# A change to a kernel

A Trainium2 kernel in raw Bass. Each change is traced through the code before it is run; then its result is given, and at the end why.

## The inputs

From the reference program:

~~~python
kernel_name = 'mk_prb_d1_jaxref_r8_9ae71d'
_drawn_inputs = setup_inputs
def setup_inputs(seed: int=0):
    np.random.seed(seed)
    _w = jnp.asarray
    def _L0_attn_setup():
        import jax, jax.numpy as jnp
        import numpy as np
        IN_DIM = 128
        OUT_DIM = 128
        key = jax.random.key(seed)
        ks = jax.random.split(key, 7)
        B, S = (4, 256)
        x = jax.random.normal(ks[0], (B, S, IN_DIM), dtype=jnp.float32)
        s = 1.0 / np.sqrt(IN_DIM)
        Wk = jax.random.uniform(ks[1], (OUT_DIM, IN_DIM), minval=-s, maxval=s, dtype=jnp.float32)
        Wq = jax.random.uniform(ks[2], (OUT_DIM, IN_DIM), minval=-s, maxval=s, dtype=jnp.float32)
        Wv = jax.random.uniform(ks[3], (OUT_DIM, IN_DIM), minval=-s, maxval=s, dtype=jnp.float32)
        bk = jax.random.uniform(ks[4], (OUT_DIM,), minval=-s, maxval=s, dtype=jnp.float32)
        bq = jax.random.uniform(ks[5], (OUT_DIM,), minval=-s, maxval=s, dtype=jnp.float32)
        bv = jax.random.uniform(ks[6], (OUT_DIM,), minval=-s, maxval=s, dtype=jnp.float32)
        return {'x': x, 'Wk': Wk, 'bk': bk, 'Wq': Wq, 'bq': bq, 'Wv': Wv, 'bv': bv}
    _L0_attn_in = _L0_attn_setup()
    def _L0_ffn_setup():
        import jax, jax.numpy as jnp
        import numpy as np
        D_MODEL = 128
        D_HIDDEN = 512
        NUM_BANKS = 16
        NUM_SELECTED = 2
        key = jax.random.key(seed)
        ks = jax.random.split(key, 7)
        s = 0.02
        return {'tensor': jax.random.normal(ks[0], (4, 128, D_MODEL), dtype=jnp.float32), 'Wr': jax.random.normal(ks[1], (D_MODEL, NUM_BANKS), dtype=jnp.float32) * s, 'br': jnp.zeros((NUM_BANKS,), dtype=jnp.float32), 'W1': jax.random.normal(ks[2], (NUM_BANKS, D_MODEL, D_HIDDEN), dtype=jnp.float32) * s, 'b1': jnp.zeros((NUM_BANKS, D_HIDDEN), dtype=jnp.float32), 'W2': jax.random.normal(ks[3], (NUM_BANKS, D_HIDDEN, D_MODEL), dtype=jnp.float32) * s, 'b2': jnp.zeros((NUM_BANKS, D_MODEL), dtype=jnp.float32)}
    _L0_ffn_in = _L0_ffn_setup()
    _d = {'L0_attn_x': _L0_attn_in['x'], 'L0_attn_Wk': _L0_attn_in['Wk'], 'L0_attn_bk': _L0_attn_in['bk'], 'L0_attn_Wq': _L0_attn_in['Wq'], 'L0_attn_bq': _L0_attn_in['bq'], 'L0_attn_Wv': _L0_attn_in['Wv'], 'L0_attn_bv': _L0_attn_in['bv'], 'L0_ffn_Wr': _L0_ffn_in['Wr'], 'L0_ffn_br': _L0_ffn_in['br'], 'L0_ffn_W1': _L0_ffn_in['W1'], 'L0_ffn_b1': _L0_ffn_in['b1'], 'L0_ffn_W2': _L0_ffn_in['W2'], 'L0_ffn_b2': _L0_ffn_in['b2']}
    _x0 = _d['L0_attn_x']
    _d['L0_attn_x'] = jax.random.normal(jax.random.fold_in(jax.random.key(seed), 1), (2, 1024, 128), dtype=_x0.dtype)
    del _x0
    return _d
def setup_inputs(seed=0):
    import zlib
    import numpy as np
    out = dict(_drawn_inputs(seed))
    spreads = {'L0_ffn_br': (0.0, 0.617), 'L0_ffn_b1': (0.0, 0.8), 'L0_ffn_b2': (0.0, 0.621)}
    factors = {'L0_attn_bk': 64.0,
     'L0_attn_bq': 30.672,
     'L0_ffn_Wr': 3.811,
     'L0_ffn_W1': 7.095,
     'L0_ffn_W2': 5.466,
     'L0_attn_Wq': 3.09}
    for name, (base, spread) in spreads.items():
        noise = np.random.default_rng([zlib.crc32(name.encode()), seed]).standard_normal(out[name].shape)
        drawn = base * np.exp(spread * noise) if base else spread * noise
        out[name] = jnp.asarray(drawn.astype(out[name].dtype))
    for name, factor in factors.items():
        out[name] = (out[name] * factor).astype(out[name].dtype)
    return out
~~~

## The kernel

This version passes the check below. Parts that the changes do not touch are left out, as marked.

~~~python
from contextlib import ExitStack
import concourse.bass as bass
from concourse import mybir
ALU = mybir.AluOpType
ACT = mybir.ActivationFunctionType
AX = mybir.AxisListType
F32 = mybir.dt.float32
F16 = mybir.dt.float16
I32 = mybir.dt.int32
P = 128
HUGE = 3.0e38
def attention_and_top2_experts(nc, x, Wk, bk, Wq, bq, Wv, bv, Wr, br, W1, b1, W2, b2, out):
    B, S, D = x.shape
    E = Wr.shape[1]
    HID = W1.shape[2]
    K = 2
    NT = B * S // P
    TB = S // P
    NCH = HID // P
    TILES = K * NT + E - 1
    EPS = 1e-5
    SCALE = float(D) ** -0.5
    G = 4
    NG = NT // G
    assert D == P and HID == NCH * P
    ROW = 2 * D + 4
    W1_HI, W1_LO, KIT_AT = 0, HID, 2 * HID
    W2_HI, W2_LO, SEL, B2F = 0, HID, 2 * HID, (2 * HID + P) // 2
    CF = B2F + D
    KIT = 2 * (CF + 1)
    EW = KIT_AT + KIT
    RAW = 6
    WG = 2
    NST, NHB, NYB = 6, 3, 4
# ... lines 35 to 41 stand in the diff
    with ExitStack() as ctx:
        def sb(name, shape, dt):
            return ctx.enter_context(nc.sbuf_tensor(name, shape, dt))
        def sem(name):
            return ctx.enter_context(nc.semaphore(name))
        xin = sb("xin", [P, NT, D], F32)
        xn = sb("xn", [P, NT, D], F32)
# ... lines 49 to 51 left out
        v = sb("v", [P, NT, D], F32)
        wts = sb("wts", [P, E, EW], F16)
        raw = sb("raw", [P, RAW, 2, HID], F32)
        probsT = sb("probsT", [P, 2, G * P], F32)
        wr = sb("wr", [P, E], F32)
        brb = sb("brb", [P, E], F32)
        bqk = sb("bqk", [P, 2], F32)
        bvb = sb("bvb", [P, D], F32)
        b1rows = sb("b1rows", [P, HID], F32)
        b1parts = sb("b1parts", [P, HID], F16)
# ... lines 62 to 66 left out
        ident = sb("ident", [P, P], F32)
        ident16 = sb("ident16", [P, P], F16)
        causal = sb("causal", [P, P], F32)
        before = sb("before", [P, P], F16)
        ones16 = sb("ones16", [P, P], F16)
        ones = sb("ones", [P, P], F32)
        tileno = sb("tileno", [P, TILES + 1], F32)
        scratch_i = sb("scratch_i", [P, TILES + 1], I32)
# ... lines 75 to 82 left out
        posi = sb("posi", [P, K, NT], I32)
        posr = sb("posr", [P, K, NT], I32)
        slotrow = sb("slotrow", [P, K, NT], I32)
        cnt = sb("cnt", [P, E], I32)
        ntile = sb("ntile", [P, E], I32)
        ntilef = sb("ntilef", [P, E], F32)
        cum = sb("cum", [P, E], F32)
        start = sb("start", [P, E], F32)
        expertf = sb("expertf", [1, TILES + 1], F32)
# ... lines 92 to 105 stand in the diff
        rsum = sb("rsum", [P, NT], F32)
        rinv = sb("rinv", [P, NT], F32)
# ... lines 108 to 110 left out
        stage_w, hid_w, xslot_w, ybuf_w = NST * KIT, NHB * 2 * HID, 3 * 2 * D, NYB * 2 * D
# ... lines 112 to 122 left out
        wqkv = early(3 * D).rearrange("p (n d) -> p n d", n=3)
        wqkvT = early(3 * D).rearrange("p (n d) -> p n d", n=3)
        b1cols = early(E * NCH).rearrange("p (e c) -> p e c", e=E)
        b1sq = early(E * NCH).rearrange("p (e c) -> p e c", e=E)
# ... lines 127 to 133 left out
        pairs = raw[:, 0:4, :, :].rearrange("p r w h -> p (r w h)").rearrange(
            "p (t k d) -> p t k d", k=K, d=D)
        slots_i = slot_space[:, :].bitcast(I32).rearrange(
            "p (t c) -> p t c", t=TILES)
        rows_i = slot_space[:, 0:K * NT * ROW].bitcast(I32).rearrange(
            "p (k t c) -> p k t c", k=K, t=NT)
        wts_f = wts[:, :, :].rearrange("p e c -> p (e c)").bitcast(F32).rearrange("p (e c) -> p e c", e=E)
        stage_f = space[:, 0:stage_w].bitcast(F32).rearrange(
            "p (s c) -> p s c", s=NST)
        wts_i = wts[:, :, :].rearrange("p e c -> p (e c)").bitcast(I32).rearrange("p (e c) -> p e c", e=E)
        stage_i = space[:, 0:stage_w].bitcast(I32).rearrange("p (s c) -> p s c", s=NST)
        pS = [ctx.enter_context(nc.psum_tensor(f"pS{n}", [P, 1024], F32)) for n in range(2)]
        pT = [ctx.enter_context(nc.psum_tensor(f"pT{n}", [P, 512], F32)) for n in range(2)]
        pO = [ctx.enter_context(nc.psum_tensor(f"pO{n}", [P, 512], F32)) for n in range(2)]
# ... lines 148 to 153 stand in the diff
        blank_sent = sem("blank_sent")
        rows_sent = sem("rows_sent")
        slots_in = [sem(f"slots_in{n}") for n in range(NXG)]
# ... lines 157 to 162 left out
        consts = sem("consts")
# ... lines 164 to 183 left out
        xbv_done = sem("xbv_done")
        sq_done = sem("sq_done")
# ... lines 186 to 193 stand in the diff
        exp_done = sem("exp_done")
        pt_done = sem("pt_done")
# ... lines 196 to 198 left out
        o_read = sem("o_read")
        xs_done = sem("xs_done")
        xs_copied = sem("xs_copied")
        l1_done = sem("l1_done")
        hi_done = sem("hi_done")
        lo_done = sem("lo_done")
# ... lines 205 to 213 left out
        def high_part(e):
            return wts[:, e, 0:4 * HID].rearrange("p (w a h) -> p w a h", w=2, a=2)[:, :, 0, :]
        def low_part(e):
            return wts[:, e, 0:4 * HID].rearrange("p (w a h) -> p w a h", w=2, a=2)[:, :, 1, :]
# ... lines 218 to 233 stand in the diff
                r = 2 * n % RAW
# ... lines 235 to 247 stand in the diff
                sp.dma_start(slots[:, a:z, :], slots_v[:, a:z, :]).then_inc(slots_in[n], 16)
            sp.wait_ge(expert_done, 1)
            sp.wait_ge(wlo_done, E)
            sp.wait_ge(b2_in, 16)
            for j in range(TILES):
                e = nc.s_assert_within(
                    sp.value_load(expert[0:1, j:j + 1]), 0, E - 1,
                    skip_runtime_bounds_check_because="a count of experts, held to E - 1 by a min")
                if j >= NST:
                    sp.wait_ge(y_done, j - NST + 1)
                sp.dma_start(stage_i[:, j % NST, :],
                             wts_i[:, bass.ds(e, 1), KIT_AT // 2:EW // 2].rearrange("p a c -> p (a c)")).then_inc(staged[j % NST], 16)
            for n in range(NYB):
                sp.wait_ge(y_sent[n], 16 * len(range(n, TILES, NYB)))
            for n in range(NYL):
                sp.dma_start(pairs[:, TYL * n:TYL * n + TYL, :, :],
                             pairs_v[:, TYL * n:TYL * n + TYL, :, :]).then_inc(pairs_in[n], 16)
            for n in range(NYL):
                sp.wait_ge(res_done, n + 1)
                sp.dma_start(out_v[:, TYL * n:TYL * n + TYL, :], xin[:, TYL * n:TYL * n + TYL, :]).then_inc(out_sent, 16)
            sp.wait_ge(out_sent, 16 * NYL)
        @block.gpsimd
        def _(pool):
            made = [0]
            def step(ins):
                made[0] += 1
                ins.then_inc(pool_step, 1)
                pool.wait_ge(pool_step, made[0])
            pool.memset(epsc[:, :], EPS)
# ... lines 277 to 282 stand in the diff
            pool.memset(before[:, :], 1.0)
            for e in range(E):
                pool.memset(rev[:, e, :], float(E - e))
# ... lines 286 to 288 left out
            step(pool.memset(ones[:, :], 1.0))
            pool.affine_select(out=before[:, :], in_=before[:, :], compare_op=ALU.is_gt, fill=0.0,
                               base=0, pattern=[[1, P]], channel_multiplier=-1)
            for k in range(K):
                pool.iota(rows_i[:, k, :, D:D + 2], pattern=[[K * P, NT], [0, 2]], base=k, channel_multiplier=K)
            pool.memset(causal[:, :], 0.0)
            step(pool.iota(scratch_i[:, :], pattern=[[1, TILES + 1]], base=0, channel_multiplier=0))
            pool.tensor_copy(tileno[:, :], scratch_i[:, :])
            pool.affine_select(out=causal[:, :], in_=causal[:, :], compare_op=ALU.is_ge, fill=-HUGE,
# ... lines 298 to 313 stand in the diff
            for t in range(NT):
# ... lines 315 to 320 stand in the diff
                pool.wait_ge(y_done, j + 1)
                pool.indirect_dma_start(pairs_dram, bass.IndirectOffsetOnAxis(ap=slots_i[:, j, D:D + 1], axis=0),
                                        ybuf[:, j % NYB, :], None, bounds_check=NT * P * K - 1,
# ... lines 324 to 339 stand in the diff
                nc.scalar.activation(std[:, G * g:G * g + G], mv[:, G * g:G * g + G, 1], ACT.Sqrt,
                                     bias=epsc[:, :]).then_inc(std_done, 1)
            def xT_copy(g):
                act.wait_ge(xT_done, g + 1)
                nc.scalar.copy(xT[:, G * P * g:G * P * (g + 1)], pT[g % 2][:, :]).then_inc(xT_copied, 1)
            def rows_hi(g):
                act.wait_ge(xn_done, g + 1)
                nc.scalar.copy(rows[:, 0, G * g:G * g + G, 0:D], xn[:, G * g:G * g + G, :]).then_inc(hi_rows, 1)
            for g in range(NG):
# ... lines 349 to 352 left out
            xT_copy(NG - 1)
            rows_hi(NG - 1)
            def squares(e):
# ... lines 356 to 364 stand in the diff
                    nc.scalar.activation(to[:, G * P * g:G * P * (g + 1)], pA(3 * g + n), ACT.Identity,
                                         bias=bqk[:, n:n + 1]).then_inc(proj_copied, 1)
# ... lines 367 to 382 stand in the diff
                if t >= 2:
                    act.wait_ge(pt_done, groups_until(t - 1))
                nc.scalar.activation(probs[:, t % 2, 0:n], pS[t % 2][:, 0:n], ACT.Exp, bias=negm[:, t:t + 1],
                                     scale=SCALE, accum_out=rsum[:, t:t + 1]).then_inc(exp_done, 1)
            def probsT_copy(t):
                u = groups_until(t)
                n = min(t % TB + 1, G) * P
                act.wait_ge(pt_done, u + 1)
# ... lines 391 to 403 stand in the diff
                    act.wait_ge(l1_done, j - 2)
                nc.scalar.copy(xslot[:, j % 3, :], pT[j % 2][:, :].bitcast(F16)[:, 0:2 * D]).then_inc(xs_copied, 1)
# ... lines 406 to 415 left out
        def _(dve):
            made = [0]
            def step(ins):
                made[0] += 1
                ins.then_inc(dve_step, 1)
                dve.wait_ge(dve_step, made[0])
            def moments(g):
                dve.wait_ge(x_in[g], 16)
                for t in range(G * g, G * g + G):
                    ins = dve.bn_stats(stats[:, t, :], xin[:, t, :])
                step(ins)
                for t in range(G * g, G * g + G):
                    ins = dve.bn_aggr(mv[:, t, :], stats[:, t, :])
                ins.then_inc(var_done, 1)
            def normalise(g):
                dve.wait_ge(std_done, g + 1)
                step(dve.reciprocal(rstd[:, G * g:G * g + G], std[:, G * g:G * g + G]))
                for t in range(G * g, G * g + G):
                    ins = dve.tensor_scalar(xn[:, t, :], xin[:, t, :], mv[:, t, 0:1], rstd[:, t:t + 1],
                                            ALU.subtract, ALU.mult)
                ins.then_inc(xn_done, 1)
            def rows_lo(g):
                dve.wait_ge(hi_rows, g + 1)
                step(dve.tensor_tensor(rows[:, 0, G * g:G * g + G, D:2 * D], xn[:, G * g:G * g + G, :],
# ... lines 440 to 445 stand in the diff
                    moments(g + 1)
                normalise(g)
# ... lines 448 to 454 stand in the diff
                return a[:, :, None].broadcast_to([P, E, NT])
            def over_experts(a):
                return a[:, None, :].broadcast_to([P, E, NT])
            def by_token(a):
                return a.rearrange("p e t -> p t e")
            step(dve.tensor_tensor(lg[:, :, :], pO[0][:, 0:NT * E].rearrange("p (t e) -> p e t", e=E),
                                   over_tiles(brb[:, :]), ALU.add))
            step(dve.tensor_reduce(best[:, 0, :], by_token(lg[:, :, :]), AX.X, ALU.max))
            for k, logits in enumerate((lg, lg2)):
                step(dve.tensor_tensor(hit[:, :, :], logits[:, :, :], over_experts(best[:, k, :]), ALU.is_equal))
                step(dve.tensor_tensor(hit[:, :, :], hit[:, :, :], rev[:, :, :], ALU.mult))
                step(dve.tensor_reduce(pick[:, :], by_token(hit[:, :, :]), AX.X, ALU.max))
                step(dve.tensor_tensor(oh[:, k, :, :], rev[:, :, :], over_experts(pick[:, :]), ALU.is_equal))
                if k == 0:
                    step(dve.scalar_tensor_tensor(out=lg2[:, :, :], in0=oh[:, 0, :, :], scalar=-HUGE,
                                                  in1=lg[:, :, :], op0=ALU.mult, op1=ALU.add))
                    step(dve.tensor_reduce(best[:, 1, :], by_token(lg2[:, :, :]), AX.X, ALU.max))
# ... lines 472 to 477 stand in the diff
            def flat(a):
                return a.rearrange("p e t -> p (e t)")
            step(dve.tensor_tensor_scan(flat(incl[:, :, :]), flat(keep[:, :, :]), total, 0.0, ALU.mult, ALU.add))
            step(dve.tensor_tensor(flat(pos[:, :, :]), flat(incl[:, :, :]), total, ALU.subtract))
            step(dve.tensor_tensor(flat(pos[:, :, :]), flat(pos[:, :, :]), rank, ALU.add))
            step(dve.tensor_scalar(cnt[:, :], incl[:, :, NT - 1], float(P - 1), None, ALU.add))
            step(dve.tensor_scalar(ntile[:, :], cnt[:, :], P.bit_length() - 1, None, ALU.logical_shift_right))
            step(dve.tensor_copy(ntilef[:, :], ntile[:, :]))
            step(dve.tensor_tensor_scan(cum[:, :], ones[:, 0:E], ntilef[:, :], 0.0, ALU.mult, ALU.add))
            step(dve.tensor_tensor(start[:, :], cum[:, :], ntilef[:, :], ALU.subtract))
            step(dve.scalar_tensor_tensor(out=pos[:, :, :], in0=over_tiles(start[:, :]), scalar=float(P),
                                          in1=pos[:, :, :], op0=ALU.mult, op1=ALU.add))
            for k in range(K):
                step(dve.tensor_tensor(hit[:, :, :], oh[:, k, :, :], pos[:, :, :], ALU.mult))
                step(dve.tensor_reduce(posk[:, k, :], by_token(hit[:, :, :]), AX.X, ALU.add))
            step(dve.tensor_copy(posi[:, :, :], posk[:, :, :]))
            dve.tensor_scalar(posr[:, :, :], posi[:, :, :], P.bit_length() - 1, None, ALU.logical_shift_right)
            step(dve.tensor_scalar(posi[:, :, :], posi[:, :, :], P - 1, None, ALU.bitwise_and))
            dve.scalar_tensor_tensor(out=slotrow[:, :, :], in0=posi[:, :, :], scalar=float(TILES),
                                     in1=posr[:, :, :], op0=ALU.mult, op1=ALU.add).then_inc(slotrow_done, 1)
            step(dve.tensor_tensor(past[:, :, :], cum[0:1, None, :].broadcast_to([1, TILES + 1, E]),
                                   tileno[0:1, :, None].broadcast_to([1, TILES + 1, E]), ALU.is_le))
            step(dve.tensor_reduce(expertf[:, :], past[:, :, :], AX.X, ALU.add))
            dve.tensor_scalar(expert[:, :], expertf[:, :], float(E - 1), None, ALU.min).then_inc(expert_done, 1)
            dve.wait_ge(ex_done, 1)
# ... lines 503 to 526 stand in the diff
            def row_max(t):
                i = t % TB
                sc = pS[t % 2]
                dve.wait_ge(s_done, t + 1)
                if i:
                    step(dve.tensor_reduce(m0[:, t:t + 1], sc[:, 0:i * P], AX.X, ALU.max))
                step(dve.tensor_tensor_reduce(out=sc[:, i * P:(i + 1) * P], in0=sc[:, i * P:(i + 1) * P],
                                              in1=causal[:, :], scale=1.0, scalar=m0[:, t:t + 1] if i else -HUGE,
                                              op0=ALU.add, op1=ALU.max, accum_out=m1[:, t:t + 1]))
                dve.tensor_scalar(negm[:, t:t + 1], m1[:, t:t + 1], -SCALE, None, ALU.mult).then_inc(max_done, 1)
            def probsT_copy(t):
                if t % TB + 1 > G:
                    n = (t % TB + 1 - G) * P
# ... lines 540 to 542 left out
                    dve.tensor_copy(probsT[:, 1, 0:n], pT[1][:, 0:n]).then_inc(pt_dve, 1)
            def attended(t):
# ... lines 545 to 580 stand in the diff
                if j >= NYB:
                    dve.wait_ge(y_sent[j % NYB], 16 * (j // NYB))
                dve.scalar_tensor_tensor(out=ybuf[:, j % NYB, :], in0=pO[j % 2][:, 0:D],
                                         scalar=stage_f[:, j % NST, CF:CF + 1],
                                         in1=stage_f[:, j % NST, B2F:B2F + D],
                                         op0=ALU.mult, op1=ALU.add).then_inc(y_done, 1)
            for j in range(TILES):
                dve.wait_ge(hi_done, j + 1)
                dve.scalar_tensor_tensor(out=hid[:, j % NHB, 1, :], in0=pA(j), scalar=0.0,
                                         in1=hid[:, j % NHB, 0, :], op0=ALU.max,
                                         op1=ALU.subtract).then_inc(lo_done, 1)
# ... lines 592 to 595 left out
            for n in range(NYL):
                dve.wait_ge(pairs_in[n], 16)
                for k in range(K):
                    for t in range(TYL * n, TYL * n + TYL):
                        ins = dve.scalar_tensor_tensor(out=xin[:, t, :], in0=pairs[:, t, k, :],
                                                       scalar=gate[:, k, t:t + 1], in1=xin[:, t, :],
                                                       op0=ALU.mult, op1=ALU.add)
                    if k == 0:
                        step(ins)
                ins.then_inc(res_done, 1)
# ... lines 606 to 611 stand in the diff
                    pe.wait_ge(xT_copied, g - 1)
                for i in range(G):
                    ins = pe.transpose(pT[g % 2][:, i * P:(i + 1) * P], xn[:, G * g + i, :], ident[:, :])
                ins.then_inc(xT_done, 1)
            def router(g):
                pe.wait_ge(xT_copied, g + 1)
                for t in range(G * g, G * g + G):
                    ins = pe.matmul(pO[0][:, t * E:(t + 1) * E], xT[:, t * P:(t + 1) * P], wr[:, :],
                                    start=True, stop=True)
                ins.then_inc(logits_done, 1)
# ... lines 622 to 635 stand in the diff
                    if 3 * g + n >= 4:
                        pe.wait_ge(proj_copied, 3 * g + n - 3)
                    if n < 2:
                        ins = pe.matmul(pA(3 * g + n), wqkvT[:, n, :], xT[:, cols], start=True, stop=True)
                    else:
                        for i in range(G):
                            t = G * g + i
# ... lines 643 to 651 stand in the diff
                              stop=True).then_inc(ranks_done, 1)
            def scores(t):
                n = (t % TB + 1) * P
                if t >= 2:
                    pe.wait_ge(exp_done, t - 1)
                if t == 0:
                    pe.wait_ge(proj_copied, 3 * NG)
                at = t // TB * S
                for a in range(0, n, 512):
                    z = min(a + 512, n)
                    ins = pe.matmul(pS[t % 2][:, a:z], qT[:, t * P:(t + 1) * P], kT[:, at + a:at + z],
                                    start=True, stop=True)
                ins.then_inc(s_done, 1)
            def probs_transposes(t):
                pe.wait_ge(exp_done, t + 1)
                if t >= 1:
                    pe.wait_ge(pt_act, t)
                    second = sum(u % TB + 1 > G for u in range(t))
                    if second:
                        pe.wait_ge(pt_dve, second)
                for a in range(0, t % TB + 1, G):
                    for j in range(a, min(a + G, t % TB + 1)):
                        ins = pe.transpose(pT[a // G][:, (j - a) * P:(j - a + 1) * P],
                                           probs[:, t % 2, j * P:(j + 1) * P], ident[:, :])
                    ins.then_inc(pt_done, 1)
            def attend(t):
                i = t % TB
# ... lines 679 to 716 stand in the diff
                pe.transpose(to[:, D:2 * D], slots[:, j, D:2 * D], ident16[:, :]).then_inc(xs_done, 1)
            def expert_of(j):
# ... lines 719 to 721 left out
            def result(r, c):
                s = stage[:, r % NST, :]
                y = pO[r % 2][:, 0:D]
# ... lines 725 to 729 left out
            def result_waits(r):
                pe.wait_ge(lo_done, r + 1)
                if r >= 2:
                    pe.wait_ge(y_done, r - 1)
# ... lines 734 to 741 stand in the diff
                    pe.matmul(bank[:, c * P:(c + 1) * P], b1parts[:, c:HID:NCH],
                              stage[:, j % NST, SEL:SEL + P], start=(c == 0), stop=False, skip_group_check=True)
                after = None
                for c in range(NCH):
# ... lines 746 to 750 left out
                    ins = pe.matmul(to, w_lo, x_hi, start=False, stop=(c == NCH - 1), skip_group_check=True)
# ... lines 752 to 760 left out
                ins.then_inc(l1_done, 1)
# ... lines 762 to 768 left out
            pe.wait_ge(b1_done, 1)
            pe.wait_ge(o_read, NT)
# ... lines 771 to 797 left out
~~~

## The check

Each version is built for the chip and then run in the instruction-level simulator with its race detector on. The run must end, and the outputs must be finite and agree with the reference within bounds. A version can fail by a data race, a semaphore race, a deadlock, NaN or inf, wrong values, a read of memory that it has not written, or a refusal by the build. The simulator fills memory that was never written with NaN and refuses most reads of bytes that still belong to an earlier tile.

## Change 1, to the kernel above

~~~diff
--- before.py
+++ after.py
@@ -35,7 +35,6 @@
     XG = 12
     NXG = -(-TILES // XG)
     NYL = 4
-    LEAD = 4
     TYL = NT // NYL
     slots_dram = nc.dram_tensor("slots_dram", (P * TILES, ROW), F16).ap()
     pairs_dram = nc.dram_tensor("pairs_dram", (NT * P * K, D), F32).ap()
@@ -92,14 +91,13 @@
         expert = sb("expert", [1, TILES + 1], I32)
         sumsq = sb("sumsq", [P, E], F32)
         b1sum = sb("b1sum", [P, E], F32)
-        nrm = sb("nrm", [P, E], F32)
         expo = sb("expo", [P, E], I32)
         expo2 = sb("expo2", [P, E], I32)
         pw = sb("pw", [P, E], I32)
-        inv = sb("inv", [P, E], F32)
         wscale = sb("wscale", [P, E], F32)
         b1s = sb("b1s", [P, 1], F32)
         b1tmp = sb("b1tmp", [P, E], F32)
+        diag = sb("diag", [P, E], F32)
         m0 = sb("m0", [P, NT], F32)
         m1 = sb("m1", [P, NT], F32)
         negm = sb("negm", [P, NT], F32)
@@ -148,6 +146,9 @@
         def pA(n):
             return pS[n % 4 // 2][:, 512 * (n % 2):512 * (n % 2) + 512]
         x_in = [sem(f"x_in{g}") for g in range(NG)]
+        router_in = sem("router_in")
+        proj_in = sem("proj_in")
+        b1cols_in = sem("b1cols_in")
         bias_in = sem("bias_in")
         b2_in = sem("b2_in")
         w_in = [sem(f"w_in{n}") for n in range(E // 2)]
@@ -186,8 +187,11 @@
         b1sum_done = sem("b1sum_done")
         sums_done = sem("sums_done")
         scale_done = sem("scale_done")
-        whi_done = sem("whi_done")
+        whi_act = sem("whi_act")
+        whi_pool = sem("whi_pool")
         wlo_done = sem("wlo_done")
+        b1s_done = sem("b1s_done")
+        b1hi_done = sem("b1hi_done")
         b1_done = sem("b1_done")
         s_done = sem("s_done")
         max_done = sem("max_done")
@@ -218,16 +222,28 @@
         block = ctx.enter_context(nc.Block())
         def groups_until(t):
             return sum(-(-(u % TB + 1) // G) for u in range(t))
-        def high_at(t):
-            return range(0, 3) if t == 0 else range(t + 2, t + 3) if t + 2 < E else range(0)
-        def low_at(t):
-            return range(0, 2) if t == 0 else range(t + 1, t + 2) if t + 1 < E else range(0)
-        def scales_at(t):
-            return [g for g in range(LEAD // WG, E // WG) if WG * g + WG - 1 - LEAD == t]
+        SQUARES = {4: (6, 7), 5: (8, 9), 6: (10,), 7: (11,), 8: (12, 13), 10: (14, 15)}
+        SCALES = {-1: (0, 1, 2), 5: (3,), 6: (4,), 8: (5,), 9: (6,), 11: (7,)}
+        HIGH = {0: (2, 3), 1: (4, 5), 5: (6,), 6: (7, 8), 7: (9,), 8: (10, 11)}
+        LOW = {0: (0,), 1: (1, 2), 2: (3, 4), 3: (5,), 6: (6, 7), 7: (8,), 8: (9, 10), 9: (11,), 10: (12,),
+               11: (13,), 12: (14,), 13: (15,)}
+        POOL_HIGH = (0, 1, 12, 13, 14, 15)
+        def sums_bank(g):
+            return pO[[t for t in SCALES if g in SCALES[t]][0] % 2]
         @block.sync
         def _(sp):
-            for g in range(NG):
+            def load_x(g):
                 sp.dma_start(xin[:, G * g:G * g + G, :], x_v[:, G * g:G * g + G, :]).then_inc(x_in[g], 16)
+            load_x(0)
+            load_x(1)
+            sp.dma_start(wr[:, :], Wr).then_inc(router_in, 16)
+            load_x(2)
+            sp.dma_start(brb[:, :], br.rearrange("(a e) -> a e", a=1).broadcast_to([P, E])).then_inc(router_in, 16)
+            load_x(3)
+            for n, w in enumerate((Wq, Wk, Wv)):
+                sp.dma_start(wqkv[:, n, :], w).then_inc(proj_in, 16)
+            sp.dma_start(bqk[:, 0:1], bq.rearrange("(p a) -> p a", a=1)).then_inc(proj_in, 16)
+            sp.dma_start(bqk[:, 1:2], bk.rearrange("(p a) -> p a", a=1)).then_inc(proj_in, 16)
             def load_weights(n):
                 if 2 * n >= RAW:
                     sp.wait_ge(wlo_done, 2 * n - RAW + 2)
@@ -235,13 +251,18 @@
                 sp.dma_start(raw[:, r:r + 2, 0, :], w1_v[:, 2 * n:2 * n + 2, :]).then_inc(w_in[n], 16)
                 sp.dma_start(raw[:, r:r + 2, 1, :], w2_v[:, 2 * n:2 * n + 2, :]).then_inc(w_in[n], 16)
             load_weights(0)
+            sp.dma_start(b1cols[:, :, :], b1.rearrange("e (p c) -> p e c", p=P)).then_inc(b1cols_in, 16)
+            load_weights(1)
+            load_weights(2)
+            sp.dma_start(bvb[:, :], bv.rearrange("(a d) -> a d", a=1).broadcast_to([P, D])).then_inc(bias_in, 16)
             sp.wait_ge(blank_made, 1)
+            for at in (0, 32):
+                sp.dma_start(b1rows[at:at + E, :], b1).then_inc(bias_in, 16)
             sp.dma_start(slots_v, blank[:, None, :].broadcast_to([P, TILES, ROW])).then_inc(blank_sent, 16)
-            for n in range(1, E // 2):
+            sp.dma_start(wts_f[:, :, KIT_AT // 2 + B2F:KIT_AT // 2 + B2F + D],
+                         b2.rearrange("(a e) d -> a e d", a=1).broadcast_to([P, E, D])).then_inc(b2_in, 16)
+            for n in range(RAW // 2, E // 2):
                 load_weights(n)
-                if n == 2:
-                    sp.dma_start(wts_f[:, :, KIT_AT // 2 + B2F:KIT_AT // 2 + B2F + D],
-                                 b2.rearrange("(a e) d -> a e d", a=1).broadcast_to([P, E, D])).then_inc(b2_in, 16)
             sp.wait_ge(rows_sent, 16 * K * NT)
             for n in range(NXG):
                 a, z = XG * n, min(XG * n + XG, TILES)
@@ -277,6 +298,7 @@
             step(pool.memset(ident[:, :], 0.0))
             pool.affine_select(out=ident[:, :], in_=ident[:, :], compare_op=ALU.not_equal, fill=1.0,
                                base=0, pattern=[[-1, P]], channel_multiplier=1).then_inc(ident_made, 1)
+            pool.memset(b1rows[:, :], 0.0)
             step(pool.memset(blank[:, :], 0.0))
             pool.iota(blank[:, :].bitcast(I32)[:, D:D + 1], pattern=[[0, 1]], base=1 << 20,
                       channel_multiplier=0).then_inc(blank_made, 1)
@@ -298,16 +320,26 @@
                                base=0, pattern=[[-1, P]], channel_multiplier=1)
             pool.tensor_copy(ident16[:, :], ident[:, :]).then_inc(consts, 1)
             pool.memset(b1parts[:, :], 0.0)
+            step(pool.tensor_copy(diag[:, :], ident[:, 0:E]))
+            pool.tensor_tensor(diag[:, :], diag[:, :], ident[:, 32:32 + E], ALU.add).then_inc(consts, 1)
             sel = wts[:, :, KIT_AT + SEL:KIT_AT + SEL + P]
             step(pool.memset(sel, 0.0))
             for half in range(2):
                 step(pool.affine_select(out=sel, in_=sel, compare_op=ALU.not_equal, fill=1.0,
                                         base=-32 * half, pattern=[[-1, E], [0, P]], channel_multiplier=1))
-            pool.wait_ge(bias_in, 16 * 11)
+            def high(n):
+                e = POOL_HIGH[n]
+                pool.wait_ge(scale_done, e // WG + 1)
+                pool.tensor_scalar(high_part(e), raw[:, e % RAW, :, :], wscale[:, e:e + 1], None,
+                                   ALU.mult).then_inc(whi_pool, 1)
+            pool.wait_ge(bias_in, 16 * 3)
             for g in range(NG):
                 pool.wait_ge(xn_done, g + 1)
-                for t in range(G * g, G * g + G):
-                    pool.tensor_tensor(xin[:, t, :], xin[:, t, :], bvb[:, :], ALU.add).then_inc(xbv_done, 1)
+                here = slice(G * g, G * g + G)
+                pool.tensor_tensor(xin[:, here, :], xin[:, here, :], bvb[:, None, :].broadcast_to([P, G, D]),
+                                   ALU.add).then_inc(xbv_done, 1)
+            for n in range(2):
+                high(n)
             pool.wait_ge(blank_sent, 16)
             pool.wait_ge(rows_done, NG)
             pool.wait_ge(slotrow_done, 1)
@@ -315,6 +347,8 @@
                 for k in range(K):
                     pool.indirect_dma_start(slots_dram, bass.IndirectOffsetOnAxis(ap=slotrow[:, k, t:t + 1], axis=0),
                                             rows[:, k, t, :], None).then_inc(rows_sent, 16)
+            for n in range(2, len(POOL_HIGH)):
+                high(n)
             for n in range(NXG):
                 pool.wait_ge(slots_in[n], 16)
             for j in range(TILES):
@@ -324,16 +358,6 @@
                                         oob_is_err=False).then_inc(y_sent[j % NYB], 16)
         @block.scalar
         def _(act):
-            act.dma_start(wr[:, :], Wr).then_inc(bias_in, 16)
-            act.dma_start(brb[:, :], br.rearrange("(a e) -> a e", a=1).broadcast_to([P, E])).then_inc(bias_in, 16)
-            act.dma_start(bqk[:, 0:1], bq.rearrange("(p a) -> p a", a=1)).then_inc(bias_in, 16)
-            act.dma_start(bqk[:, 1:2], bk.rearrange("(p a) -> p a", a=1)).then_inc(bias_in, 16)
-            act.dma_start(bvb[:, :], bv.rearrange("(a d) -> a d", a=1).broadcast_to([P, D])).then_inc(bias_in, 16)
-            act.dma_start(b1rows[0:E, :], b1).then_inc(bias_in, 16)
-            act.dma_start(b1rows[32:32 + E, :], b1).then_inc(bias_in, 16)
-            act.dma_start(b1cols[:, :, :], b1.rearrange("e (p c) -> p e c", p=P)).then_inc(bias_in, 16)
-            for n, w in enumerate((Wq, Wk, Wv)):
-                act.dma_start(wqkv[:, n, :], w).then_inc(bias_in, 16)
             act.wait_ge(ident_made, 1)
             def std_of(g):
                 act.wait_ge(var_done, g + 1)
@@ -356,9 +380,11 @@
                 act.wait_ge(w_in[e // 2], 32)
                 nc.scalar.activation(low_part(e), raw[:, e % RAW, :, :], ACT.Square, scale=16.0,
                                      accum_out=sumsq[:, e:e + 1]).then_inc(sq_done, 1)
+            squares(0)
+            squares(1)
             act.wait_ge(wT_done, 1)
             nc.scalar.copy(wqkvT[:, :, :], pO[1][:, 0:3 * D].rearrange("p (n d) -> p n d", n=3)).then_inc(wT_copied, 1)
-            act.wait_ge(bias_in, 16 * 11)
+            act.wait_ge(proj_in, 16 * 5)
             for g in range(NG):
                 for n, to in enumerate((qT, kT)):
                     act.wait_ge(proj_done, 3 * g + n + 1)
@@ -367,16 +393,16 @@
                 act.wait_ge(proj_done, 3 * g + 3)
                 nc.scalar.copy(v[:, G * g:G * g + G, :],
                                pA(3 * g + 2).rearrange("p (t d) -> p t d", t=G)).then_inc(proj_copied, 1)
-                if g < NG - 1:
-                    for e in range(2 * g, min(2 * g + 2, LEAD)):
-                        squares(e)
+                if g < 2:
+                    squares(2 * g + 2)
+                    squares(2 * g + 3)
             act.wait_ge(gap_done, 1)
             nc.scalar.activation(ex[:, :, :], ex[:, :, :], ACT.Exp)
             nc.scalar.activation(gap[:, :], gap[:, :], ACT.Exp).then_inc(ex_done, 1)
             def high(e):
                 act.wait_ge(scale_done, e // WG + 1)
                 nc.scalar.activation(high_part(e), raw[:, e % RAW, :, :], ACT.Copy,
-                                     scale=wscale[:, e:e + 1]).then_inc(whi_done, 1)
+                                     scale=wscale[:, e:e + 1]).then_inc(whi_act, 1)
             def softmax(t):
                 n = (t % TB + 1) * P
                 act.wait_ge(max_done, t + 1)
@@ -391,13 +417,19 @@
                 if t >= 1:
                     act.wait_ge(o_done, t)
                 nc.scalar.copy(probsT[:, 0, 0:n], pT[0][:, 0:n]).then_inc(pt_act, 1)
+            softmax(0)
+            softmax(1)
             for t in range(NT):
-                softmax(t)
-                if t + LEAD < E:
-                    squares(t + LEAD)
                 probsT_copy(t)
-                for e in high_at(t):
+                for e in SQUARES.get(t, ()):
+                    squares(e)
+                if t + 2 < NT:
+                    softmax(t + 2)
+                for e in HIGH.get(t, ()):
                     high(e)
+            act.wait_ge(b1s_done, 1)
+            nc.scalar.activation(b1parts[0:32 + E, :], b1rows[0:32 + E, :], ACT.Copy,
+                                 scale=b1s[0:32 + E, :]).then_inc(b1hi_done, 1)
             def xs_copy(j):
                 act.wait_ge(xs_done, j + 1)
                 if j >= 3:
@@ -440,6 +472,22 @@
                                        rows[:, 0, G * g:G * g + G, 0:D], ALU.subtract))
                 dve.tensor_copy(rows[:, 1, G * g:G * g + G, 0:2 * D],
                                 rows[:, 0, G * g:G * g + G, 0:2 * D]).then_inc(rows_done, 1)
+            def b1_norms():
+                dve.wait_ge(b1cols_in, 16)
+                step(dve.tensor_tensor(b1sq[:, :, :], b1cols[:, :, :], b1cols[:, :, :], ALU.mult))
+                step(dve.tensor_reduce(b1sum[:, :], b1sq[:, :, :], AX.X, ALU.add))
+                dve.tensor_scalar(b1sum[:, :], b1sum[:, :], 2.0 ** -120, None, ALU.max).then_inc(b1sum_done, 1)
+            def scales(g):
+                s = slice(WG * g, WG * g + WG)
+                dve.wait_ge(sums_done, g + 1)
+                step(dve.tensor_scalar(expo[:, s], sums_bank(g)[:, 0:WG].bitcast(I32), 1, None, ALU.logical_shift_right))
+                step(dve.tensor_scalar(expo2[:, s], expo[:, s], float(127 << 22), None, ALU.add))
+                step(dve.tensor_scalar(pw[:, s], expo2[:, s], 0xFF << 23, None, ALU.bitwise_and))
+                dve.tensor_scalar(wscale[:, s].bitcast(I32), pw[:, s], -1.0, float((254 + 13) << 23), ALU.mult,
+                                  ALU.add).then_inc(scale_done, 1)
+                dve.scalar_tensor_tensor(out=wts_f[:, s, KIT_AT // 2 + CF], in0=pw[:, s].bitcast(F32),
+                                         scalar=2.0 ** -26, in1=pw[:, s].bitcast(F32),
+                                         op0=ALU.mult, op1=ALU.mult)
             moments(0)
             for g in range(NG):
                 if g + 1 < NG:
@@ -448,7 +496,8 @@
                 if g:
                     rows_lo(g - 1)
             rows_lo(NG - 1)
-            dve.wait_ge(bias_in, 16 * 11)
+            b1_norms()
+            dve.wait_ge(router_in, 32)
             dve.wait_ge(consts, 1)
             dve.wait_ge(logits_done, NG)
             def over_tiles(a):
@@ -472,6 +521,7 @@
             dve.tensor_tensor(chosen[:, :, :], oh[:, 0, :, :], oh[:, 1, :, :], ALU.add).then_inc(chosen_done, 1)
             dve.tensor_tensor(ex[:, :, :], lg[:, :, :], over_experts(best[:, 0, :]), ALU.subtract)
             dve.tensor_tensor(gap[:, :], best[:, 1, :], best[:, 0, :], ALU.subtract).then_inc(gap_done, 1)
+            scales(0)
             dve.wait_ge(ranks_done, 1)
             rank = pO[0][:, 0:E * NT]
             total = pO[0][:, E * NT:2 * E * NT]
@@ -503,24 +553,11 @@
             step(dve.tensor_reduce(exsum[:, :], by_token(ex[:, :, :]), AX.X, ALU.add))
             step(dve.reciprocal(gate[:, 0, :], exsum[:, :]))
             dve.tensor_tensor(gate[:, 1, :], gate[:, 0, :], gap[:, :], ALU.mult)
-            def b1_norms():
-                step(dve.tensor_tensor(b1sq[:, :, :], b1cols[:, :, :], b1cols[:, :, :], ALU.mult))
-                dve.tensor_reduce(b1sum[:, :], b1sq[:, :, :], AX.X, ALU.add).then_inc(b1sum_done, 1)
-            def scales(g):
-                s = slice(WG * g, WG * g + WG)
-                dve.wait_ge(sums_done, g + 1)
-                step(dve.tensor_scalar(nrm[:, s], pO[1][:, 0:WG], 2.0 ** -120, None, ALU.max))
-                step(dve.tensor_scalar(expo[:, s], nrm[:, s].bitcast(I32), 23, None, ALU.logical_shift_right))
-                step(dve.tensor_scalar(expo2[:, s], expo[:, s], 127.0, None, ALU.add))
-                step(dve.tensor_scalar(pw[:, s], expo2[:, s], 1, 23, ALU.logical_shift_right,
-                                       ALU.logical_shift_left))
-                step(dve.reciprocal(inv[:, s], pw[:, s].bitcast(F32)))
-                dve.tensor_scalar(wscale[:, s], inv[:, s], 2.0 ** 13, None, ALU.mult).then_inc(scale_done, 1)
-                dve.scalar_tensor_tensor(out=wts_f[:, s, KIT_AT // 2 + CF], in0=pw[:, s].bitcast(F32),
-                                         scalar=2.0 ** -26, in1=pw[:, s].bitcast(F32),
-                                         op0=ALU.mult, op1=ALU.mult)
             def low(e):
-                dve.wait_ge(whi_done, e + 1)
+                if e in POOL_HIGH:
+                    dve.wait_ge(whi_pool, POOL_HIGH.index(e) + 1)
+                else:
+                    dve.wait_ge(whi_act, sum(a not in POOL_HIGH for a in range(e + 1)))
                 dve.wait_ge(scale_done, e // WG + 1)
                 dve.scalar_tensor_tensor(out=low_part(e), in0=raw[:, e % RAW, :, :], scalar=wscale[:, e:e + 1],
                                          in1=high_part(e), op0=ALU.mult, op1=ALU.subtract).then_inc(wlo_done, 1)
@@ -545,36 +582,34 @@
                 dve.wait_ge(exp_done, t + 1)
                 step(dve.reciprocal(rinv[:, t:t + 1], rsum[:, t:t + 1]))
                 dve.wait_ge(o_done, t + 1)
-                dve.wait_ge(xbv_done, t + 1)
-                dve.scalar_tensor_tensor(out=xin[:, t, :], in0=pO[0][:, 0:D], scalar=rinv[:, t:t + 1],
+                dve.wait_ge(xbv_done, t // G + 1)
+                dve.scalar_tensor_tensor(out=xin[:, t, :], in0=pO[t % 2][:, 0:D], scalar=rinv[:, t:t + 1],
                                          in1=xin[:, t, :], op0=ALU.mult, op1=ALU.add).then_inc(o_read, 1)
-            b1_norms()
-            for g in range(LEAD // WG):
-                scales(g)
+            def b1_factors():
+                dve.wait_ge(consts, 2)
+                step(dve.tensor_tensor(b1tmp[0:32 + E, :], wscale[0:32 + E, :], diag[0:32 + E, :], ALU.mult))
+                dve.tensor_reduce(b1s[0:32 + E, :], b1tmp[0:32 + E, :], AX.X, ALU.add).then_inc(b1s_done, 1)
+            scales(1)
+            scales(2)
             row_max(0)
+            row_max(1)
             for t in range(NT):
-                if t + 1 < NT:
-                    row_max(t + 1)
+                for g in SCALES.get(t, ()):
+                    scales(g)
                 probsT_copy(t)
-                attended(t)
-                for g in scales_at(t):
-                    scales(g)
-                for e in low_at(t):
+                if t + 2 < NT:
+                    row_max(t + 2)
+                if t:
+                    attended(t - 1)
+                for e in LOW.get(t, ()):
                     low(e)
-            hi_b, lo_b = b1parts[0:E, :], b1parts[32:32 + E, :]
-            for at in (0, 32):
-                dve.tensor_tensor(b1tmp[at:at + E, :], wscale[at:at + E, :], ident[at:at + E, at:at + E], ALU.mult)
-            step(dve.memset(b1s[:, :], 0.0))
-            for at in (0, 32):
-                ins = dve.tensor_reduce(b1s[at:at + E, :], b1tmp[at:at + E, :], AX.X, ALU.add)
-            step(ins)
-            for at in (0, 32):
-                ins = dve.tensor_scalar(b1rows[at:at + E, :], b1rows[at:at + E, :], b1s[at:at + E, :], None, ALU.mult)
-            step(ins)
-            step(dve.tensor_copy(hi_b, b1rows[0:E, :]))
-            step(dve.tensor_copy(lo_b, b1rows[32:32 + E, :]))
-            step(dve.tensor_tensor(b1rows[32:32 + E, :], b1rows[32:32 + E, :], lo_b, ALU.subtract))
-            dve.tensor_copy(lo_b, b1rows[32:32 + E, :]).then_inc(b1_done, 1)
+                if t == max(SCALES):
+                    b1_factors()
+            dve.wait_ge(b1hi_done, 1)
+            dve.scalar_tensor_tensor(out=b1parts[32:32 + E, :], in0=b1rows[32:32 + E, :],
+                                     scalar=b1s[32:32 + E, :], in1=b1parts[32:32 + E, :], op0=ALU.mult,
+                                     op1=ALU.subtract).then_inc(b1_done, 1)
+            attended(NT - 1)
             def y_of(j):
                 dve.wait_ge(l2_done, j + 1)
                 dve.wait_ge(staged[j % NST], 16 * (j // NST + 1))
@@ -606,6 +641,14 @@
         @block.tensor
         def _(pe):
             pe.wait_ge(ident_made, 1)
+            def weight_sums(g):
+                pe.wait_ge(sq_done, WG * (g + 1))
+                pe.wait_ge(b1sum_done, 1)
+                if g:
+                    pe.wait_ge(scale_done, g)
+                s = slice(WG * g, WG * g + WG)
+                pe.matmul(sums_bank(g)[:, 0:WG], ones[:, :], sumsq[:, s], start=True, stop=False)
+                pe.matmul(sums_bank(g)[:, 0:WG], ones[:, :], b1sum[:, s], start=False, stop=True).then_inc(sums_done, 1)
             def x_transposes(g):
                 pe.wait_ge(xn_done, g + 1)
                 if g >= 2:
@@ -622,14 +665,17 @@
             for g in range(NG):
                 x_transposes(g)
                 if g == 1:
-                    pe.wait_ge(bias_in, 16 * 11)
+                    pe.wait_ge(router_in, 32)
                 if g:
                     router(g - 1)
+            pe.wait_ge(proj_in, 16 * 5)
             for n in range(3):
                 ins = pe.transpose(pO[1][:, n * D:(n + 1) * D], wqkv[:, n, :], ident[:, :])
             ins.then_inc(wT_done, 1)
             router(NG - 1)
+            pe.wait_ge(consts, 1)
             pe.wait_ge(wT_copied, 1)
+            weight_sums(0)
             for g in range(NG):
                 cols = slice(G * P * g, G * P * (g + 1))
                 for n in range(3):
@@ -643,9 +689,10 @@
                             ins = pe.matmul(pA(3 * g + 2)[:, i * D:(i + 1) * D], xT[:, t * P:(t + 1) * P],
                                             wqkvT[:, 2, :], start=True, stop=True)
                     ins.then_inc(proj_done, 1)
+                if g in (1, 2):
+                    weight_sums(g)
                 if g == 1:
                     pe.wait_ge(chosen_done, 1)
-                    pe.wait_ge(consts, 1)
                     m = chosen[:, :, :].rearrange("p e t -> p (e t)")
                     pe.matmul(pO[0][:, 0:E * NT], before[:, :], m, start=True, stop=True)
                     pe.matmul(pO[0][:, E * NT:2 * E * NT], ones16[:, :], m, start=True,
@@ -679,38 +726,33 @@
                 pe.wait_ge(pt_act, t + 1)
                 if i + 1 > G:
                     pe.wait_ge(pt_dve, sum(u % TB + 1 > G for u in range(t + 1)))
-                if t:
-                    pe.wait_ge(o_read, t)
-                else:
+                if t >= 2:
+                    pe.wait_ge(o_read, t - 1)
+                if t == 0:
                     pe.wait_ge(slotrow_done, 1)
+                for g in SCALES.get(t if t != 1 else -1, ()):
+                    pe.wait_ge(scale_done, g + 1)
                 for j in range(i + 1):
-                    ins = pe.matmul(pO[0][:, 0:D], probsT[:, j // G, j % G * P:(j % G + 1) * P],
+                    ins = pe.matmul(pO[t % 2][:, 0:D], probsT[:, j // G, j % G * P:(j % G + 1) * P],
                                     v[:, t // TB * TB + j, :], start=(j == 0), stop=(j == i))
                 ins.then_inc(o_done, 1)
-            def weight_sums(g):
-                pe.wait_ge(sq_done, WG * (g + 1))
-                pe.wait_ge(b1sum_done, 1)
-                if g:
-                    pe.wait_ge(scale_done, g)
-                s = slice(WG * g, WG * g + WG)
-                pe.matmul(pO[1][:, 0:WG], ones[:, :], sumsq[:, s], start=True, stop=False)
-                pe.matmul(pO[1][:, 0:WG], ones[:, :], b1sum[:, s], start=False, stop=True).then_inc(sums_done, 1)
-            for g in range(LEAD // WG):
-                weight_sums(g)
             scores(0)
             scores(1)
+            probs_transposes(0)
+            scores(2)
             for t in range(NT):
-                probs_transposes(t)
-                if t + 2 < NT:
-                    scores(t + 2)
+                if t + 1 < NT:
+                    probs_transposes(t + 1)
                 attend(t)
-                for g in scales_at(t):
+                if t + 3 < NT:
+                    scores(t + 3)
+                for g in SCALES.get(t + 1, ()):
+                    pe.wait_ge(o_read, t)
                     weight_sums(g)
             def slot_transposes(j):
-                pe.wait_ge(slots_in[j // XG], 16)
-                if j >= 2:
-                    pe.wait_ge(xs_copied, j - 1)
-                else:
+                if j % XG == 0:
+                    pe.wait_ge(slots_in[j // XG], 16)
+                if j < 2:
                     pe.wait_ge(pt_act, NT)
                 to = pT[j % 2][:, :].bitcast(F16)
                 pe.transpose(to[:, 0:D], slots[:, j, 0:D], ident16[:, :])
@@ -734,8 +776,6 @@
             def hidden(j, e, r):
                 pe.wait_ge(xs_copied, j + 1)
                 pe.wait_ge(staged[j % NST], 16 * (j // NST + 1))
-                if j >= 4:
-                    pe.wait_ge(lo_done, j - 3)
                 bank = pA(j)
                 x_hi, x_lo = xslot[:, j % 3, 0:D], xslot[:, j % 3, D:2 * D]
                 for c in range(NCH):
~~~

### Trace

1. The hunks in order.
- Constants and tensors: `LEAD`, `nrm`, `inv` go; `diag` [P,E] F32 arrives.
- Semaphores: `router_in`, `proj_in`, `b1cols_in`, `whi_act`, `whi_pool`, `b1s_done`, `b1hi_done` are new; `whi_done` goes.
- Tables `SQUARES`, `SCALES`, `HIGH`, `LOW`, `POOL_HIGH`, and `sums_bank`, choose iterations and a `pO` bank.
- Sync: parameter loads move here from the scalar queue; `b1rows`, `bvb` count on `bias_in`.
- Pool: zeroes `b1rows`, makes `diag`, adds `bvb` per group (`xbv_done` now 4), does six `high`.
- Scalar: squares 0 and 1 before `wT_done`, 2 to 5 inside the projection loop, the rest by table; softmax runs two ahead; `b1parts` high half.
- Vector: `b1_norms` moves up, `scales` is rewritten with `scales(0)` before `ranks_done`, 1 and 2 before `row_max(0)`; `attended` lags one tile and reads `pO[t % 2]`.
- Tensor: `weight_sums` moves into the projection phase for groups 0 to 2, then by table; `attend` alternates banks; waits in `slot_transposes` and `hidden` are trimmed.

2. Sizes. B=2, S=1024, so NT=16, NG=4, G=4, TB=8, E=16, WG=2, giving eight scale groups.

3. `bias_in`. The increments are `bvb` and two `b1rows` rows, 48 in all; the pool waits `16 * 3`. `proj_in` gets three weights and two `bqk` columns, 80, matching `16 * 5`. `router_in` gets `wr` and `brb`, 32. `b1cols_in` gets 16. All four waits are for the full count.

4. `b1rows`: are the DMA writes ordered after the memset? The pool issues the memset, then `step(pool.memset(blank...))`, then the iota carrying `blank_made`. Each Q7 core works through its own queue, and an instruction's completion needs all eight cores, so `blank_made` comes after the zeros. Sync waits `blank_made` before both row DMAs.

5. `b1rows` read on scalar behind `b1s_done` only. The vector engine issues `b1_factors` at t = 11, after `attended(0)` to `attended(10)`, which waited `xbv_done`; the pool raised that after `bias_in` 48. The chain is closed through `xbv_done`.

6. `diag`: partitions 0 to 15 take `ident[:, 0:E]`, partitions 32 to 47 take the second slice; 16 to 31 are zero. `dve.wait_ge(consts, 2)` follows the second increment. `b1parts` is zeroed before that same increment, so the scalar write comes later.

7. Raw slots. `load_weights(3)` waits `wlo_done` 2; `LOW` has 0 at t=0 and 1, 2 at t=1, so it is met before `SQUARES[4]` needs experts 6 and 7. `load_weights(7)` waits 10; by the end of t=8 eleven lows (0 to 10) are done, before `SQUARES[10]`. `low` runs in ascending e, so the counts name the right slots.

8. First trip of `weight_sums`. Group 0 is under key -1, and -1 % 2 is 1, so it uses `pO[1]`, free after `wT_copied`. It needs `sq_done` 2 (scalar squares 0 and 1, before its `wT_done` wait) and `b1sum_done` (vector, after `rows_lo(NG - 1)`). Neither depends on a projection. The matmuls issue and `sums_done` becomes 1.

9. Projection loop on the tensor queue. At g = 0 it issues projections 0 to 2. At g = 1 it issues 3 to 5, with `proj_copied` waits of 1 and 2 for indices 4 and 5, then `weight_sums(1)`: `sq_done` 4 and `scale_done` 1. Scalar does squares 2 and 3 after its g = 0 copies. `scales(0)` on the vector engine follows `gap_done` and needs only `logits_done` and `sums_done` 1. So `scale_done` reaches 1 and this trip goes through; then `chosen_done` is met and the ranks matmuls issue.

10. At g = 2 projections 6 to 8 issue, raising `proj_done` to 9, then `if g in (1, 2): weight_sums(g)` calls `weight_sums(2)`. It runs `if g: pe.wait_ge(scale_done, g)`, so it needs `scale_done` 2. Which instruction raises it to 2? `scales(1)`, the only next call.

11. Where does the vector engine stand when `scales(1)` is due? After `scales(0)` its stream is `dve.wait_ge(ranks_done, 1)`, the position arithmetic, `expert_done`, then `dve.wait_ge(ex_done, 1)`, the `exsum` and `gate` steps, and only below them `scales(1)`. So `scale_done` 2 requires `ex_done`.

12. Who raises `ex_done`? Scalar: `nc.scalar.activation(gap[:, :], gap[:, :], ACT.Exp).then_inc(ex_done, 1)`, placed after the whole `for g in range(NG)` loop and the `gap_done` wait. That loop at g = 3 begins with `act.wait_ge(proj_done, 3 * g + n + 1)`, which is 10 for n = 0, and ends at 12.

13. Who raises `proj_done` to 10? The tensor queue at g = 3, after `weight_sums(2)`. Its queue may pull only weight loads ahead and keeps matmuls in program order, by the Trainium skill's TensorE page; a wait in the stream holds the later projection anyway. The cycle is therefore: tensor waits `scale_done` 2, held by vector; vector waits `ex_done`, held by scalar; scalar waits `proj_done` 10, held by tensor.

14. Could another printed line break it? `scale_done` is incremented only in `scales`; calls are `scales(0)`, `scales(1)`, `scales(2)` and the table calls later. `ex_done` has one increment. The old order had `weight_sums` after the projection loop, so these waits were then harmless. The stretch from `scales(0)` to `ex_done` on vector is all printed, as is the scalar loop. No schedule avoids it, since every wait is fixed in its stream.

15. Remaining places, briefly. In `scales`, adding 127 << 22 happens on fp32 arithmetic over integers around 2^30; the mask keeps only the exponent field, so rounding of low bits matters only near a power boundary, which changes a scale consistently for both uses. `wscale` as 267 << 23 minus `pw` involves multiples of 2^23, exact in fp32. `attend` waits `o_read` t - 1 for its alternating bank, which frees the bank used two tiles earlier. `hidden` drops its `lo_done` wait; whether an earlier `result_waits` supplies it rests partly on unprinted lines. None of these is reached.

16. Weighing. The three-engine cycle at the third projection group is certain on every schedule and comes before attention starts. No race or wrong value seen earlier competes with it. The forecast is that tensor, vector and scalar stop for ever, reported as a deadlock.

Verdict before the run: it deadlocks (chance of passing: 3 in 100).

### Result

The version deadlocked.

~~~text
DeadlockException: Deadlock detected!
simulate(): machine quiescent with 67 timeline(s) still parked — deadlock:
  core 0 I-1106: parked on SemWait { wait: SyncWait { sync_type: semaphore, id: 159, ant_name: Some("proj_done"), wait_mode: sem_ge_imm, wait_value: Some(10), wait_reg: None }, receive_overhead_ns: 8 }
  core 0 I-1695: parked on SemWait { wait: SyncWait { sync_type: semaphore, id: 158, ant_name: Some("ex_done"), wait_mode: sem_ge_imm, wait_value: Some(1), wait_reg: None }, receive_overhead_ns: 7 }
[cut]
~~~

## Trying a fix

Steps 9 to 13 found this fault. The message prints `proj_done` 10, scalar's wait at g = 3, and `ex_done` 1, vector's wait before `scales(1)`. Tensor's wait for `scale_done` 2 is not shown, as the message is cut. The repair must raise that count before vector waits for `ex_done`.

~~~diff
--- before.py
+++ after.py
@@ -523,4 +523,5 @@
             dve.tensor_tensor(gap[:, :], best[:, 1, :], best[:, 0, :], ALU.subtract).then_inc(gap_done, 1)
             scales(0)
+            scales(1)
             dve.wait_ge(ranks_done, 1)
             rank = pO[0][:, 0:E * NT]
@@ -590,5 +591,4 @@
                 step(dve.tensor_tensor(b1tmp[0:32 + E, :], wscale[0:32 + E, :], diag[0:32 + E, :], ALU.mult))
                 dve.tensor_reduce(b1s[0:32 + E, :], b1tmp[0:32 + E, :], AX.X, ALU.add).then_inc(b1s_done, 1)
-            scales(1)
             scales(2)
             row_max(0)
~~~

`scales(1)` now needs only `sums_done` 2, which tensor raises before its `chosen_done` wait, from squares 2 and 3 and `scale_done` 1. Tensor then passes `weight_sums(2)` and reaches projection 9. `scales(2)` can stay, since only `attend(1)` and `weight_sums(3)` wait for count 3. The bank order and the number of increments are unchanged. The remaining risk is a race or a wrong value in the attention or expert phases, which the deadlock hid; the printed table counts agree there. Chance of passing: 77 in 100.

The patched version passed the check.

The run confirms that the moved `scales(1)` opens the ring, and no second fault showed; the patched version was not run on a chip. The patch cures the fault and gives up no part of the change. By the code, `weight_sums(2)` after the projection loop would do too, so it is false that the repair "must raise that count before vector waits for `ex_done`". The forecast's "only `attend(1)` and `weight_sums(3)` wait for count 3" is false: `high` and `low` of experts 4 and 5 also do.

## Why change 1 failed

The rule is in the code: each queue stops at an unmet wait. The original kernel placed its `weight_sums` calls after the projection loop, which protected its `scales` calls below the `ex_done` wait. A chip would hang too, since these waits are in its instruction streams (not run).

The trace in hindsight. Steps 10 to 13 decided it, and they hold.

Two side claims are false. Step 9 says `scales(0)` "needs only `logits_done` and `sums_done` 1"; ahead of it the vector queue also waits for `x_in`, `std_done`, `hi_rows`, `b1cols_in`, `router_in` and `consts`. None needs a projection, so the finding stands. Step 15 ends with "None of these is reached", which is false for `scales`: by step 9 itself `scales(0)` runs and raises `scale_done` to 1 before the stop.

Step 15 left `hidden`'s dropped `lo_done` wait resting partly on unprinted lines. The patched version neither restores that wait nor changes the `scales` arithmetic, and it passed, so in the simulator and on the check's inputs neither is a fault; the chip stays untested.

To carry over. When a block with a semaphore wait moves into an earlier loop on one engine, follow that wait to its increment, list every wait ahead of it on the raising queue, and check whether any needs a later trip of that same loop.
